# A change to a kernel

A Trainium2 kernel in raw Bass. Each change is traced through the code before it is run; then its result is given, and at the end why.

## The inputs

The reference program's inputs, by name, type and shape:

~~~text
L0_attn_x: float32 [1, 4096, 256]
L0_attn_Wq: float32 [256, 256]
L0_attn_bq: float32 [256]
L0_attn_Wk: float32 [2, 256, 256]
L0_attn_bk: float32 [2, 256]
L0_attn_Wv: float32 [2, 256, 256]
L0_attn_bv: float32 [2, 256]
L0_attn_Wo: float32 [256, 256]
L0_attn_bo: float32 [256]
L0_attn_ln_g: float32 [256]
L0_attn_ln_b: float32 [256]
L0_ffn_gate_w: float32 [256, 8]
L0_ffn_bias: float32 [8]
L0_ffn_up_w: float32 [8, 256, 1024]
L0_ffn_up_b: float32 [8, 1024]
L0_ffn_down_w: float32 [8, 1024, 256]
L0_ffn_down_b: float32 [8, 256]
L0_ffn_sw_up: float32 [256, 1024]
L0_ffn_sb_up: float32 [1024]
L0_ffn_sw_down: float32 [1024, 256]
L0_ffn_sb_down: float32 [256]
L0_c: float32 [1, 256]
L0_wmod: float32 [256, 1536]
~~~

## The kernel

This version passes the check below. Parts that the changes do not touch are left out, as marked.

~~~python
# ... lines 1 to 3 stand in the diff
ALU = mybir.AluOpType
ACT = mybir.ActivationFunctionType
F32 = mybir.dt.float32
F32R = mybir.dt.float32r
BF16 = mybir.dt.bfloat16
U32 = mybir.dt.uint32
I32 = mybir.dt.int32
AX = mybir.AxisListType
P = 128
N, C = 4096, 256
NT = N // P
TG = 4
NG = NT // TG
CK = C // P
HEADS, D = 16, 16
KV = 2
E, TOPK = 8, 2
INNER = 4 * C
MK = INNER // P
TR = 2 * P
REG = N + TR
# ... lines 25 to 31 left out
EPS_LN, EPS = 1e-5, 1e-6
HALF = 512
SRAW = 229312 - 2 * CK * INNER * 4
class Map:
    def __init__(self, nc, start):
        self.nc, self.at = nc, start
# ... lines 38 to 45 left out
def adaln_block(nc, x, Wq, bq, Wk, bk, Wv, bv, Wo, bo, ln_g, ln_b, gate_w, gate_b, up_w, up_b,
# ... lines 47 to 49 left out
    sem = lambda name: ctx.enter_context(nc.semaphore(name))
# ... lines 51 to 57 left out
    def wait(eng, semaphore, value):
        eng.wait_ge(semaphore, value)
        if not isinstance(value, int):
            eng.sem_inc(waited, 1)
# ... lines 62 to 77 stand in the diff
    one_f = keep("one_f", [P, P], F32)
    x_at = keep.at
    X = keep("X", [P, NT, C], F32)
    mv1 = keep("mv1", [P, NT, 2], F32)
    rs1 = keep("rs1", [P, 4, NT], F32)
    gate_a = keep("gate_a", [P, C], F32)
    scale_b = keep("scale_b", [P, C], F32)
    shift_b = keep("shift_b", [P, C], F32)
    gate_fb = keep("gate_fb", [P, C], F32)
    bo_row = keep("bo_row", [P, C], F32)
    sbd_row = keep("sbd_row", [P, C], F32)
    idt = keep("idt", [P, NT], U32)
# ... lines 90 to 96 stand in the diff
    etab = keep("etab", [P, ETL], I32)
    ktab = keep("ktab", [P, ETL], I32)
    stab = keep("stab", [P, ETL], I32)
    rtab = keep("rtab", [P, ETL], I32)
    ntab = keep("ntab", [P, ETL], I32)
    vtab = keep("vtab", [P, ETL - FULL], I32)
    ubias = keep("ubias", [P, E * MK], F32)
    phase = keep.at
    att = Map(nc, phase)
    su = att("su", [P, 2, CK, INNER], F32R)
# ... lines 107 to 114 stand in the diff
    bq_col = att("bq_col", [P, CK], F32)
    tri = att("tri", [P, P], BF16)
    one_b = att("one_b", [P, P], BF16)
    q_at = att.at
# ... lines 119 to 150 left out
    gw_raw = b1("gw_raw", [P, CK, E], F32)
# ... lines 152 to 159 left out
    sq_a = Map(nc, SRAW)("sq_a", [P, TG, CK, HALF], F32)
    b2 = Map(nc, after_q)
    q5 = b2("q5", [P, CK, HALF], F32)
    sq_c = b2("sq_c", [P, CK, HALF], F32)
    nq = b2("nq", [P, 2, NG * TG * HEADS], F32)
    square_of = lambda g: (sq_a[:, 3], sq_a[:, 2], ksq[:], sq_c[:], sq_a[:, 0], sq_a[:, 1], sq_a[:, 2], sq_a[:, 3])[g]
    DONE = 3
    NQ = TG * HEADS
# ... lines 168 to 176 left out
    c_col = b1("c_col", [P, CK], F32)
    c_act = b1("c_act", [P, CK], F32)
    s_col = b1("s_col", [P, CK], F32)
# ... lines 180 to 186 stand in the diff
    x_in = [sem(f"x_in{g}") for g in range(5)]
    x_of = (0, 1, 2, 3, 3, 4, 4, 4)
    (consts, c_silu, c_spread, mod_mm, mod_ok, wt_mm, wa_ok, w_hi1, w_lo1, kb_mm, kb_ok, qb_mm, qb_ok, pool0,
# ... lines 190 to 201 left out
    later = lambda g, n: not isinstance(g, int) or g >= n
# ... lines 203 to 207 left out
    with ExitStack() as mem, nc.Block(no_gpsimd_drain=True) as block:
# ... lines 209 to 212 left out
        def _(sp):
# ... lines 214 to 217 left out
            sp.dma_start(X[:, 0:TG], x_v[:, 0:TG]).then_inc(x_in[0], 16)
            sp.dma_start(bk_row[:], bk.rearrange("k c -> (k c)").partition_broadcast(P)).then_inc(ld_b, 16)
            sp.dma_start(bq_col[:], bq.rearrange("(k p) -> p k", p=P)).then_inc(ld_b, 16)
            for g in (1, 2):
                sp.dma_start(X[:, TG * g:TG * g + TG], x_v[:, TG * g:TG * g + TG]).then_inc(x_in[x_of[g]], 16)
# ... lines 223 to 225 left out
            for g in (3, 4):
                sp.dma_start(X[:, TG * g:TG * g + TG], x_v[:, TG * g:TG * g + TG]).then_inc(x_in[x_of[g]], 16)
# ... lines 228 to 234 stand in the diff
                (gw_raw[:], gate_w.rearrange("(k p) e -> p k e", p=P)),
                (ub_raw[:], up_b.rearrange("e (m p) -> (e m) p", p=P)),
            ):
                sp.dma_start(dst, src).then_inc(ld_row, 16)
            for g in range(5, NG):
                sp.dma_start(X[:, TG * g:TG * g + TG], x_v[:, TG * g:TG * g + TG]).then_inc(x_in[x_of[g]], 16)
# ... lines 241 to 246 left out
        def _(pool):
            step = [0]
            def link(ins):
                step[0] += 1
                ins.then_inc(pool0, 1)
                pool.wait_ge(pool0, step[0])
# ... lines 253 to 263 left out
            for k in range(CK):
                ins = nc.gpsimd.affine_select(out=eye2[:, k], in_=eye2[:, k], compare_op=ALU.not_equal, fill=1.0,
                                              base=P * k, pattern=[[-1, C]], channel_multiplier=1)
            link(ins)
            nc.gpsimd.memset(expo[:, 0], 0.5)
            nc.gpsimd.memset(expo[:, 1], -0.5).then_inc(consts, 1)
# ... lines 270 to 276 stand in the diff
                                         base=0, pattern=[[-D, P // D]], channel_multiplier=1))
            link(nc.gpsimd.affine_select(out=heads[:], in_=heads[:], compare_op=ALU.is_ge, fill=0.0,
                                         base=D - 1, pattern=[[D, P // D]], channel_multiplier=-1))
            bl = blocks[:].rearrange("p (h d) -> p h d", d=D)
            link(nc.gpsimd.affine_select(out=bl, in_=one_f[:].rearrange("p (h d) -> p h d", d=D),
                                         compare_op=ALU.is_ge, fill=0.0,
                                         base=0, pattern=[[-D, P // D], [0, D]], channel_multiplier=1))
            link(nc.gpsimd.affine_select(out=bl, in_=bl, compare_op=ALU.is_ge, fill=0.0,
                                         base=D - 1, pattern=[[D, P // D], [0, D]], channel_multiplier=-1))
            link(nc.gpsimd.iota(idt[:], [[1, NT]], base=0, channel_multiplier=NT))
            link(nc.gpsimd.iota(idb[:, :, 0:1], [[1, NT], [0, 1]], base=BIG, channel_multiplier=NT,
                                allow_small_or_imprecise_dtypes=True))
            link(nc.gpsimd.iota(idb[:, :, 1:2], [[2, NT], [0, 1]], base=1, channel_multiplier=2 * NT,
                                allow_small_or_imprecise_dtypes=True))
            link(nc.gpsimd.iota(iota_e[:], [[1, E]], base=0, channel_multiplier=0,
                                allow_small_or_imprecise_dtypes=True))
            link(nc.gpsimd.iota(reg_e[:], [[REG, E]], base=0, channel_multiplier=0,
# ... lines 294 to 301 stand in the diff
                nc.gpsimd.tensor_tensor(wA[:, 3 + i], wA[:, 3 + i], eye2[:], ALU.add).then_inc(v_eye, 1)
            rstd(2)
# ... lines 304 to 327 left out
            def split(n):
# ... lines 329 to 335 left out
                nc.gpsimd.tensor_tensor(w[:, 1], src, f32(w[:, 0]), ALU.subtract).then_inc(sw_lo, 1)
# ... lines 337 to 345 left out
        def _(act):
# ... lines 347 to 451 left out
            nc.scalar.activation(q5[:], qT[:, :, 0:HALF], ACT.Identity, bias=expo[:, 0, 0:1]).then_inc(q_pre, 1)
# ... lines 453 to 464 left out
        def _(pe):
# ... lines 466 to 557 left out
            def output():
                pe.wait_ge(row_cp, 1)
                weight(5, 0).then_inc(wo_mm, 1)
                pe.wait_ge(ld_row, 16 * N_ROW)
                pe.wait_ge(v_raw, 2)
                nc.tensor.transpose(psG[:, 2, 0:E * MK], ub_raw[:], ident[0:E * MK, 0:E * MK]).then_inc(ub_mm, 1)
# ... lines 564 to 645 left out
        def _(dve):
            def statistics(g):
                dve.wait_ge(x_in[x_of[g]], 16 * x_of.count(x_of[g]))
                for n in range(TG * g, TG * g + TG):
                    nc.vector.bn_stats(bn0[:, n], X[:, n]).then_inc(x_stat, 1)
# ... lines 651 to 667 left out
            nc.vector.tensor_copy(c_rows[:], c_act[:].unsqueeze(2).broadcast_to([P, CK, P])).then_inc(c_spread, 1)
# ... lines 669 to 674 left out
            nc.vector.tensor_copy(sa_rows[:], psG[:, 0, 0:CK].unsqueeze(2).broadcast_to([P, CK, P])).then_inc(mod_ok, 1)
# ... lines 676 to 699 left out
            def body(g, more):
# ... lines 701 to 705 left out
                def reduce(t):
                    dve.wait_ge(k_sq, TG * g + t + 1)
                    nc.vector.tensor_reduce(kss[:, t], ksq[:, t % 2].rearrange("p (h d) -> p h d", d=D),
                                            AX.X, ALU.add).then_inc(k_red, 1)
                n = [0]
                def link(ins):
                    n[0] += 1
                    ins.then_inc(k_inv, 1)
                    dve.wait_ge(k_inv, INVERSE * g + n[0])
# ... lines 715 to 718 left out
                if not g:
# ... lines 720 to 724 left out
                    dve.wait_ge(ld_row, 16 * N_ROW)
# ... lines 726 to 773 left out
            def chain(ins):
# ... lines 775 to 778 left out
            nc.vector.tensor_copy(nq[:, 0, 0:NQ], psT[:, 1, 0:NQ]).then_inc(nm_ev, 1)
# ... lines 780 to 803 left out
            nc.vector.tensor_copy(nq[:, 0, NQ:DONE * NQ], psT[:, 1, NQ:DONE * NQ]).then_inc(nm_ev, 1)
    oz = b2("oz", [P, TG, C], F32)
    bn2 = b2("bn2", [P, 2, TG, 6], F32)
    mv2 = b2("mv2", [P, 2, TG, 2], F32)
# ... lines 808 to 814 stand in the diff
    ghi = b2("ghi", [P, 3, HALF], F32R)
    glo = b2("glo", [P, 3, HALF], F32R)
# ... lines 817 to 837 stand in the diff
    ntl = b2("ntl", [P, E], F32)
    used = b2("used", [P, E], F32)
# ... lines 840 to 848 left out
    tcmp = gej[:].rearrange("p j e -> p (j e)")[:, 0:E * NT // 2].rearrange("p (e t) -> p e t", e=E)
    tabf = b2("tabf", [P, 4, ETL], F32)
    pari = b2("pari", [P, ETL], I32)
    cap = b2("cap", [P, E], F32)
# ... lines 853 to 876 left out
    def load_rows(sp, row, u):
        sp.dma_start(hin[:, u], hs[bass.ds(row, TR), 0:C].rearrange("(h p) c -> p h c", p=P)).then_inc(h_in[u], 16)
    def load_tails(sp, row, u):
        sp.dma_start(meta[:, u], hs[bass.ds(row, TR), C:ROW].rearrange("(h p) c -> p h c", p=P)).then_inc(m_in[u], 16)
    up_v = up_w.rearrange("e (k p) n -> e p k n", p=P)
    down_v = down_w.rearrange("e (k p) n -> e p k n", p=P)
    def weights(sp, e):
        sp.dma_start(raw_up[:], up_v[bass.ds(e, 1)].rearrange("a p k n -> p (a k) n")).then_inc(up_in, 16)
        sp.dma_start(raw_dn[:], down_v[bass.ds(e, 1)].rearrange("a p k n -> p (a k) n")).then_inc(dn_in, 16)
    def split_hi(act, n, s, which=(0, 1), halves=(0, 1)):
# ... lines 887 to 893 left out
    def split_lo(dve, n, s, which=(0, 1), halves=(0, 1)):
        for i in which:
            src = (raw_up, raw_dn)[i][:].rearrange("p k n -> p (k n)")
            hi, lo = [(wup, wdn)[i][s][:, a].rearrange("p k n -> p (k n)") for a in range(2)]
            for h in halves:
                at = slice(h * W // 2, (h + 1) * W // 2)
                dve.wait_ge(w_hi, 4 * n + 2 * i + h + 1)
                ins = nc.vector.tensor_tensor(lo[:, at], src[:, at], f32(hi[:, at]), ALU.subtract)
            if halves[-1] == 1:
# ... lines 903 to 912 stand in the diff
        body(1, 1, True, True)
        body(2, 0, True, True)
# ... lines 915 to 919 left out
    PASSES = ((0, 0), (0, 1), (1, 0))
    psY = ctx.enter_context(nc.psum_tensor("psY", [P, 2, HALF], F32))
    with ExitStack() as mem, nc.Block(no_gpsimd_drain=True) as block:
        psU = mem.enter_context(nc.psum_tensor("psU", [P, 2, HALF], F32))
# ... lines 924 to 930 stand in the diff
        def _(pe):
            def body(g, q, att_on, ffn_on):
                f, r = g - 1, 1 - q
                first = isinstance(g, int) and g == 0
# ... lines 935 to 950 left out
                def outs(h):
                    if not h:
                        pe.wait_ge(q_pre, g + 1)
                    if later(g, 1):
                        pe.wait_ge(th_lo, 2 * g) if h else pe.wait_ge(x_ev, 2 * g - 1)
# ... lines 956 to 961 left out
                def turn_z(k):
                    pe.wait_ge(zo_ok, TG * g + TG)
                    if later(g, 1):
                        pe.wait_ge(th_lo, 2 * g - 1 + k)
# ... lines 966 to 968 left out
                def attend(h):
                    if not h:
                        pe.wait_ge(o_ev, 2 * g + 1)
                        pe.wait_ge(tz_lo, 2 * g + 2)
# ... lines 973 to 980 left out
                    mm.then_inc(a_mm, 1)
                def turn_h(k):
                    pe.wait_ge(h2_ok, TG * g + TG)
                    pe.wait_ge(x_ev, 2 * g + 2)
                    for t in range(TG):
                        mm = nc.tensor.transpose(psZ[:, k, t * P:(t + 1) * P], h2[:, q, t, k * P:(k + 1) * P], ident[:])
                    mm.then_inc(th_mm, 1)
                def gate():
                    pe.wait_ge(th_lo, 2 * f + 2)
                    if later(f, 1):
                        pe.wait_ge(u_g, MK * f)
                    else:
# ... lines 993 to 1001 stand in the diff
                    wait(pe, gt_cp, f + 1)
# ... lines 1003 to 1010 stand in the diff
                    nc.tensor.matmul(psM[:, RANK:RANK + TG * E], tri[:], ohb[:].rearrange("p t e -> p (t e)"),
                                     start=True, stop=False, skip_group_check=True)
# ... lines 1013 to 1020 left out
                    mm.then_inc(rt_mm, 1)
                def up(m):
                    if later(f, 1) or m >= 2:
                        pe.wait_ge(u_g, MK * f + m - 1)
                    if m == 0:
                        pe.wait_ge(th_lo, 2 * f + 2)
# ... lines 1027 to 1065 left out
                if isinstance(g, int) and g == 1:
                    pe.wait_ge(gt_ev, 1)
# ... lines 1068 to 1103 left out
        def _(act):
            def body(g, q, att_on, ffn_on):
# ... lines 1106 to 1109 left out
                def gelu(m):
# ... lines 1111 to 1113 left out
                    nc.scalar.activation(gf[:, m % 2], psU[:, m % 2], ACT.Gelu, bias=sbu[:, m:m + 1]).then_inc(u_g, 1)
# ... lines 1115 to 1118 left out
                def query(n, o):
                    act.wait_ge(q_mm, CK * n + o + 1)
                    nc.scalar.activation(qT[:, o, HALF * n:HALF * n + HALF], (psU, psY)[n - LATER][:, o], ACT.Silu,
                                         bias=bq_col[:, o:o + 1]).then_inc(q_silu, 1)
                def square(n):
                    act.wait_ge(q_silu, CK * n + CK)
# ... lines 1125 to 1135 stand in the diff
                            split_hi(act, 0, 0, (0,), (m - 5,))
# ... lines 1137 to 1143 stand in the diff
                if first:
                    query(LATER, 0)
                if att_on:
# ... lines 1147 to 1172 left out
        def _(dve):
            def body(g, q, att_on, ffn_on):
                f, r = g - 1, 1 - q
                def tile(t):
                    return X[:, bass.ds(TG * g + t, 1), :].rearrange("p a c -> p (a c)")
                def norm_read(lo, hi):
# ... lines 1179 to 1187 stand in the diff
                    inv = nq[:, 1, bass.ds(NQ * g + 2 * h * HEADS, 2 * HEADS)].unsqueeze(2).broadcast_to([P, 2 * HEADS, D])
                    nc.vector.tensor_tensor(oz[:, 2 * h:2 * h + 2].rearrange("p t (h d) -> p (t h) d", d=D),
                                            out_bank[h].rearrange("p (h d) -> p h d", d=D), inv, ALU.mult
                                            ).then_inc(o_ev, 1)
                def out_stats(h):
                    wait(dve, o_ev, 2 * g + h + 1)
                    for t in (2 * h, 2 * h + 1):
                        nc.vector.bn_stats(bn2[:, 0, t], oz[:, t]).then_inc(self2, 1)
# ... lines 1196 to 1198 left out
                def out_norm():
                    dve.wait_ge(rstd2, 2 * g + 1)
                    for t in range(TG):
                        nc.vector.tensor_scalar(oz[:, t], oz[:, t], mv2[:, 0, t, 0:1], rs2[:, 0, 1, t:t + 1],
                                                ALU.subtract, ALU.mult).then_inc(zo_ok, 1)
                def low_z(k):
                    dve.wait_ge(tz_hi, 2 * g + k + 1)
                    nc.vector.tensor_tensor(zT[:, 1, k], psZ[:, k], f32(zT[:, 0, k]), ALU.subtract).then_inc(tz_lo, 1)
                def x_read(h):
                    dve.wait_ge(a_mm, 2 * g + h + 1)
                    dve.wait_ge(xb_ok, 16 * g + 16)
                    pair = X[:, bass.ds(TG * g + 2 * h, 2), :].rearrange("p t c -> p (t c)")
                    nc.vector.tensor_tensor(pair, sum_bank[h], pair, ALU.add).then_inc(x_ev, 1)
                    wait(dve, x_ev, 2 * g + h + 1)
                    for t in (2 * h, 2 * h + 1):
                        nc.vector.bn_stats(bn2[:, 1, t], tile(t)).then_inc(self2, 1)
# ... lines 1215 to 1224 stand in the diff
                def x_norm():
# ... lines 1226 to 1232 stand in the diff
                                                       ALU.mult, ALU.add).then_inc(h2_ok, 1)
                def low_h(k):
                    dve.wait_ge(th_hi, 2 * g + k + 1)
                    nc.vector.tensor_tensor(h2T[:, q, 1, k], psZ[:, k], f32(h2T[:, q, 0, k]), ALU.subtract
                                            ).then_inc(th_lo, 1)
                def low_g(m):
                    if ffn_on:
                        dve.wait_ge(u_hi, MK * f + m + 1)
                        nc.vector.tensor_tensor(glo[:, m % 3], gf[:, m % 2], f32(ghi[:, m % 3]), ALU.subtract
                                                ).then_inc(u_lo, 1)
                ROUTE = 20
                n = [0]
# ... lines 1245 to 1304 stand in the diff
                    dve.wait_ge(d_mm, MK * f + MK)
                    if later(f, 1):
                        dve.wait_ge(sh_st, 16 * f)
                    for h in range(2):
                        nc.vector.scalar_tensor_tensor(sh[:, 2 * h:2 * h + 2],
                                                       psY[:, h].rearrange("p (t c) -> p t c", c=C), 0.1,
                                                       sbd_row[:].unsqueeze(1).broadcast_to([P, 2, C]),
                                                       ALU.mult, ALU.add).then_inc(sh_ev, 1)
                if not att_on:
# ... lines 1314 to 1320 stand in the diff
                    place()
                    low_g(1)
                    low_g(2)
                    dve.wait_ge(rt_dve, ROUTE * NG)
# ... lines 1325 to 1332 left out
                    low_g(6)
                    table_slots()
                    low_g(7)
# ... lines 1336 to 1380 stand in the diff
                ins.then_inc(rq_ok, 1)
                dve.wait_ge(rq_ok, nn[0])
            tn = [0]
            def link(ins):
                tn[0] += 1
                ins.then_inc(tb_d, 1)
                dve.wait_ge(tb_d, tn[0])
# ... lines 1388 to 1394 stand in the diff
                link(nc.vector.tensor_tensor(gecm[:], io_t[:].unsqueeze(2).broadcast_to([P, ETL, E]), per_tile(tend[:]),
                                             ALU.is_ge))
                last = gecm[:, :, 0:E - 1]
# ... lines 1398 to 1404 stand in the diff
                link(nc.vector.tensor_reduce(nxt[:], tsel[:], AX.X, ALU.add))
                link(nc.vector.scalar_tensor_tensor(nxt[:], nxt[:], float(E), nxt[:], ALU.is_lt, ALU.mult))
                link(nc.vector.tensor_tensor(nxt[:], nxt[:], used[:], ALU.mult))
# ... lines 1408 to 1415 left out
            def table_spans():
                last = gecm[:, :, 0:E - 1]
                link(nc.vector.tensor_scalar(jump[:], ntl[:], -float(TR), float(REG), ALU.mult, ALU.add))
# ... lines 1419 to 1425 stand in the diff
                last = gecm[:, :, 0:E - 1]
                link(nc.vector.tensor_tensor(gej[:, :, 0:E - 1], last, per_tile(dcap[:, 0:E - 1]), ALU.mult))
                link(nc.vector.tensor_reduce(tabf[:, 1], gej[:, :, 0:E - 1], AX.X, ALU.add))
                link(nc.vector.scalar_tensor_tensor(tabf[:, 1], tabf[:, 1], cap[:, 0:1], nomf[:], ALU.add, ALU.min))
# ... lines 1430 to 1442 left out
            pf_ok = sem("pf_ok")
            staggered(dve, body)
        @block.gpsimd
        def _(pool):
            def body(g, q, att_on, ffn_on):
                f, r = g - 1, 1 - q
                def rstd(i):
# ... lines 1450 to 1452 left out
                    nc.gpsimd.tensor_tensor(rs2[:, i, 1], rs2[:, i, 0], expo[:, 1, 0:TG], ALU.pow).then_inc(rstd2, 1)
                def bias(g):
                    xg = X[:, bass.ds(TG * g, TG), :]
                    pool.dma_start(xg, bo_row[:].unsqueeze(1).broadcast_to([P, TG, C]), accum_op=ALU.add
                                   ).then_inc(xb_ok, 16)
                def scatter():
                    if isinstance(f, int) and f == 0:
                        pool.wait_ge(pad_st, 16 * E)
                    wait(pool, pos_ok, f + 1)
# ... lines 1462 to 1478 stand in the diff
                n[0] += 1
                ins.then_inc(tb_pool, 1)
                wait(pool, tb_pool, n[0])
            link(nc.gpsimd.iota(io_t[:], [[1, ETL]], base=0, channel_multiplier=0,
                                allow_small_or_imprecise_dtypes=True))
            link(nc.gpsimd.iota(io_k[:], [[0, E], [TR, NT // 2]], base=0, channel_multiplier=0,
                                allow_small_or_imprecise_dtypes=True))
# ... lines 1486 to 1495 left out
        def _(sp):
            sp.wait_ge(tb_c, 1)
            for e in range(E):
                sp.dma_start(hs[e * REG:e * REG + TR, :].rearrange("(h p) c -> p h c", p=P),
                             prow[:].unsqueeze(1).broadcast_to([P, 2, ROW])).then_inc(pad_st, 16)
# ... lines 1501 to 1503 left out
            for f in range(NG - 1):
                sp.wait_ge(sh_ev, 2 * f + 2)
                sp.dma_start(shd_v[:, bass.ds(TG * f, TG), :], sh[:]).then_inc(sh_st, 16)
                sp.wait_ge(x_ev, 2 * f + 2)
                sp.dma_start(xr_v[:, bass.ds(TG * f, TG), :], X[:, bass.ds(TG * f, TG), :]).then_inc(x_st, 16)
            sp.wait_ge(x_ev, 2 * NG)
            sp.dma_start(xr_v[:, TG * (NG - 1):NT, :], X[:, TG * (NG - 1):NT, :]).then_inc(x_st, 16)
# ... lines 1511 to 1514 left out
            sp.wait_ge(scat, 16 * TG * TOPK * NG)
# ... lines 1516 to 1540 left out
    MC = MK // 2
    def tiles(eng, body, last=None):
# ... lines 1543 to 1563 left out
    with ExitStack() as mem, nc.Block(no_gpsimd_drain=True) as block:
        psU = mem.enter_context(nc.psum_tensor("psUp", [P, MC, HALF], F32))
# ... lines 1566 to 1568 left out
        def _(sp):
# ... lines 1570 to 1597 left out
            sp.dma_start(shd_v[:, TG * (NG - 1):NT, :], sh[:]).then_inc(sh_st, 16)
            sp.dma_start(dbias[:], down_b.partition_broadcast(P)).then_inc(db_in, 16)
# ... lines 1600 to 1665 left out
        def _(act):
# ... lines 1667 to 1678 left out
            def chunk(j, u, e, c):
# ... lines 1680 to 1682 left out
                for m in range(2):
                    nc.scalar.activation(gu[:, c % 2, m], psU[:, c, m * TR:(m + 1) * TR], ACT.Gelu,
                                         bias=ubias[:, bass.ds(e * MK + 2 * c + m, 1)]).then_inc(eu_g, 1)
# ... lines 1686 to 1701 left out
            def last(j):
# ... lines 1703 to 1723 left out
        def _(dve):
# ... lines 1725 to 1731 left out
            def low(j, u):
                dve.wait_ge(ht_hi, j + 1)
                nc.vector.tensor_tensor(eT[:, u, 1].rearrange("p k n -> p (k n)"), psH[:],
                                        f32(eT[:, u, 0].rearrange("p k n -> p (k n)")), ALU.subtract).then_inc(ht_lo, 1)
            def low_g(j, u, c):
                dve.wait_ge(eu_hi, MC * j + c + 1)
                nc.vector.tensor_tensor(gTl[:, u, 2 * c:2 * c + 2], gu[:, c % 2],
                                        f32(gTh[:, u, 2 * c:2 * c + 2]), ALU.subtract).then_inc(eu_lo, 1)
            def targets(j, u, i):
# ... lines 1741 to 1744 left out
                tok, half, hi = [meta[:, u, :, n:n + 1].rearrange("p h a -> p (h a)") for n in (E + 1, E + 2, E + 3)]
                nc.vector.scalar_tensor_tensor(own[:], hi, nomf[:, bass.ds(j, 1)], hi, ALU.is_ge, ALU.mult).then_inc(ix_c, 1)
# ... lines 1747 to 1750 left out
                nc.vector.scalar_tensor_tensor(widx[:, u], sec[:], float(BIG), half, ALU.mult, ALU.add).then_inc(ix_ok, 1)
                nc.vector.scalar_tensor_tensor(oidx[:, u], sec[:], -float(BIG), tok, ALU.mult, ALU.add).then_inc(ix_ok, 1)
            def result(j, u, e):
# ... lines 1754 to 1756 left out
                nc.vector.tensor_tensor(yc[:], psE[:, u].rearrange("p (h c) -> p h c", c=C),
                                        dbias[:, bass.ds(e, 1), :].broadcast_to([P, 2, C]), ALU.add).then_inc(ey_ev, 1)
# ... lines 1759 to 1797 left out
            def last(j):
# ... lines 1799 to 1836 left out
        def _(pool):
# ... lines 1838 to 1851 left out
            def body(j, u, more, i):
# ... lines 1853 to 1855 left out
                for h in range(2):
                    first = bass.IndirectOffsetOnAxis(ap=widx[:, u, h:h + 1], axis=0)
# ... lines 1858 to 1869 left out
            def last(j):
# ... lines 1871 to 1873 left out
            nc.gpsimd.iota(iota_h[:], [[P, 2]], base=0, channel_multiplier=1,
                           allow_small_or_imprecise_dtypes=True).then_inc(io_ok, 1)
# ... lines 1876 to 1899 left out
~~~

## The check

Each version is built for the chip and then run in the instruction-level simulator with its race detector on. The run must end, and the outputs must be finite and agree with the reference within bounds. A version can fail by a data race, a semaphore race, a deadlock, NaN or inf, wrong values, a read of memory that it has not written, or a refusal by the build. The simulator fills memory that was never written with NaN and refuses most reads of bytes that still belong to an earlier tile. The race detector takes semaphore waits and drains, with what follows from them, as order. Queue order serves between TensorE's matmuls and transposes, except in the row-tile case below; on another engine it does not order a compute instruction's write after an earlier compute instruction's read, whatever the distance. It also counts as data races, when nothing orders them, two engines on one PSUM bank and 32-partition quadrant, reads included; two matmuls from different row tiles of one tiling mode into one bank and quadrant; and two Pool instructions in which different Q7 cores both read or both write the same 16 partitions, the cores being counted from each operand's start partition. A wait on an engine's compute instruction covers its earlier compute instructions. Most reads of SBUF or PSUM bytes last written under another tensor's name are refused, padding included.

## Change 1, to the kernel above

~~~diff
--- before.py
+++ after.py
@@ -1,3 +1,4 @@
+import math
 from contextlib import ExitStack
 import concourse.bass as bass
 from concourse import mybir
@@ -62,16 +63,18 @@
     def inverse_guess(link, y, x, t):
         link(nc.vector.tensor_scalar(t.bitcast(I32), x.bitcast(I32), 1, None, ALU.logical_shift_right))
         link(nc.vector.tensor_scalar(y.bitcast(I32), t.bitcast(I32), -1.0, float(0x5F3759DF), ALU.mult, ALU.add))
-    def inverse_step(link, y, x, t, n):
+    def inverse_slope(link, y, x, t):
         link(nc.vector.tensor_tensor(t, y, y, ALU.mult))
         link(nc.vector.scalar_tensor_tensor(t, x, -0.5, t, ALU.mult, ALU.mult))
+    def inverse_move(link, y, t, n):
         if n == 2:
             link(nc.vector.scalar_tensor_tensor(t, y, -EPS, t, ALU.mult, ALU.add))
         link(nc.vector.scalar_tensor_tensor(y, t, 1.5, y, ALU.add, ALU.mult))
     def inverse_norm(link, y, x, t):
         inverse_guess(link, y, x, t)
         for n in range(3):
-            inverse_step(link, y, x, t, n)
+            inverse_slope(link, y, x, t)
+            inverse_move(link, y, t, n)
     INVERSE = 12
     keep = Map(nc, -(-nc.sbuf_base // 64) * 64)
     ident = keep("ident", [P, P], F32)
@@ -90,7 +93,8 @@
     idb = keep("idb", [P, NT, 2], F32)
     rowf = keep("rowf", [P, ETL], F32)
     nomf = keep("nomf", [P, ETL], F32)
-    run = keep("run", [P, E], F32)
+    runs = keep("runs", [P, 2, E], F32)
+    run = runs[:, 0]
     expo = keep("expo", [P, 2, 128], F32)
     iota_e = keep("iota_e", [P, E], F32)
     reg_e = keep("reg_e", [P, E], F32)
@@ -107,8 +111,8 @@
     sd = att("sd", [P, 2, MK, C], F32R)
     wo_at = att.at
     wo = att("wo", [P, 2, CK, C], F32R)
-    gw = att("gw", [P, 2, CK, E], F32R)
-    gb_row = att("gb_row", [P, E], F32)
+    gw = att("gw", [P, CK, 2, E], F32R)
+    gb_col = att("gb_col", [P, 1], F32)
     sbu = att("sbu", [P, MK], F32)
     state = att("state", [P, CK, P], F32)
     heads = att("heads", [P, P // D], F32)
@@ -180,7 +184,7 @@
     sa_col = b1("sa_col", [P, CK], F32)
     sa_rows = b1("sa_rows", [P, CK, P], F32)
     assert b1.at <= SRAW, (b1.at, SRAW)
-    N_ROW = 9
+    N_ROW = 10
     ld_c, ld_ma, ld_mb, ld_b, ld_row, ld_sh, ld_v = [sem(n) for n in (
         "ld_c", "ld_ma", "ld_mb", "ld_b", "ld_row", "ld_sh", "ld_v")]
     ld_w = [sem(f"ld_w{i}") for i in range(3)]
@@ -228,7 +232,8 @@
             for dst, src in (
                 (bv_row[:], bv.rearrange("k c -> (k c)").partition_broadcast(P)),
                 (bo_row[:], bo.partition_broadcast(P)), (sbd_row[:], sb_down.partition_broadcast(P)),
-                (gb_row[:], gate_b.partition_broadcast(P)),
+                (gb_col[0:E], gate_b.rearrange("(e a) -> e a", a=1)),
+                (gb_col[E:2 * E], gate_b.rearrange("(e a) -> e a", a=1)),
                 (lng_col[:], ln_g.rearrange("(k p) -> p k", p=P)),
                 (lnb_col[:], ln_b.rearrange("(k p) -> p k", p=P)),
                 (sbu[:], sb_up.rearrange("(k p) -> p k", p=P)),
@@ -270,7 +275,8 @@
             rstd(0)
             nc.gpsimd.memset(one_b[:], 1.0)
             link(nc.gpsimd.memset(one_f[:], 1.0))
-            nc.gpsimd.memset(run[:], 0.0)
+            nc.gpsimd.memset(run, 0.0)
+            nc.gpsimd.iota(runs[:, 1], [[REG, E]], base=0, channel_multiplier=0, allow_small_or_imprecise_dtypes=True)
             link(nc.gpsimd.affine_select(out=tri[:], in_=one_b[:], compare_op=ALU.is_gt, fill=0.0, base=0,
                                          pattern=[[1, P]], channel_multiplier=-1))
             link(nc.gpsimd.affine_select(out=heads[:], in_=one_f[:, :P // D], compare_op=ALU.is_ge, fill=0.0,
@@ -294,8 +300,9 @@
                                 allow_small_or_imprecise_dtypes=True))
             rstd(1)
             pool.wait_ge(ld_row, 16 * N_ROW)
-            link(nc.gpsimd.tensor_copy(gw[:, 0], gw_raw[:]))
-            nc.gpsimd.tensor_tensor(gw[:, 1], gw_raw[:], f32(gw[:, 0]), ALU.subtract)
+            link(nc.gpsimd.tensor_copy(gw[:, :, 0], gw_raw[:]))
+            nc.gpsimd.tensor_tensor(gw[:, :, 1], gw_raw[:], f32(gw[:, :, 0]), ALU.subtract)
+            nc.gpsimd.tensor_scalar(gb_col[0:2 * E], gb_col[0:2 * E], 0.5, None, ALU.mult)
             nc.gpsimd.tensor_scalar(sbd_row[:], sbd_row[:], 0.1, None, ALU.mult)
             for i in range(KV):
                 pool.wait_ge(v_raw, i + 1)
@@ -808,7 +815,7 @@
     rs2 = b2("rs2", [P, 2, 2, TG], F32)
     zT = b2("zT", [P, 2, CK, HALF], F32R)
     z2 = b2("z2", [P, TG, C], F32)
-    lgT = z2[0:E, 0:HALF // C].rearrange("e a c -> e (a c)")
+    lgT = z2[0:2 * E, 0:HALF // C].rearrange("e a c -> e (a c)")
     assert b2.at <= late_at, (b2.at, late_at)
     b2 = Map(nc, late_at)
     gf = b2("gf", [P, 2, HALF], F32)
@@ -817,21 +824,24 @@
     assert b2.at >= late_end, (b2.at, late_end)
     h2 = b2("h2", [P, 2, TG, ROW], F32)
     lg = b2("lg", [P, TG, E], F32)
-    sc = b2("sc", [P, TG, E], F32)
+    ex = b2("ex", [P, TOPK, TG], F32)
+    sc = b2("sc", [P, TOPK, TG], F32)
+    inv_e = b2("inv_e", [P, TOPK, TG], F32)
     h2T = b2("h2T", [P, 2, 2, CK, HALF], F32R)
     sh = b2("sh", [P, TG, C], F32)
     mx = b2("mx", [P, TG, E], F32)
     ix = b2("ix", [P, TG, E], U32)
-    ixf = b2("ixf", [P, TG, TOPK], F32)
+    ixf = b2("ixf", [P, TOPK, TG], F32)
     oh = b2("oh", [P, TOPK, TG, E], F32)
     ohb = b2("ohb", [P, TG, E], BF16)
     rk = b2("rk", [P, TG, E], F32)
-    rk2 = b2("rk2", [P, TG, E], F32)
-    pf = b2("pf", [P, TG, TOPK], F32)
-    post = b2("post", [P, 2, TG, TOPK], U32)
+    rk2 = b2("rk2", [P, TOPK, TG, E], F32)
+    pf = b2("pf", [P, TOPK, TG], F32)
+    post = b2("post", [P, 2, TOPK, TG], U32)
+    sg = b2("sg", [P, TOPK, TG], F32)
     dn = b2("dn", [P, 2, TG], F32)
-    wt = b2("wt", [P, TG, TOPK], F32)
-    wd = b2("wd", [P, 2, TG, E], F32)
+    wt = b2("wt", [P, TOPK, TG], F32)
+    wd = b2("wd", [P, TOPK, TG, E], F32)
     io_t = b2("io_t", [P, ETL], F32)
     io_v = b2("io_v", [P, ETL - FULL], F32)
     io_k = b2("io_k", [P, E, NT // 2], F32)
@@ -903,10 +913,10 @@
                 ins.then_inc(w_ok, 1)
     names = ("o_mm", "o_ev", "stat2", "self2", "rse2",
              "rstd2", "zo_ok", "tz_mm", "tz_hi", "tz_lo", "xb_ok", "a_mm", "x_ev", "z2_ok", "h2_set", "h2_ok",
-             "th_mm", "th_hi", "th_lo", "gt_row", "gt_cp", "gt_mm", "gt_ev", "gt_sc", "rt_dve", "rt_oh", "rt_mm", "pos_ok",
+             "th_mm", "th_hi", "th_lo", "gt_row", "gt_cp", "gt_mm", "gt_ev", "mx_ok", "ex_ok", "sg_ok", "rt_dve", "rt_oh", "rt_mm", "pos_ok",
              "scat", "u_mm", "u_g", "u_hi", "u_lo", "d_mm", "sh_ev", "sh_st", "x_st", "zero_st")
     (o_mm, o_ev, stat2, self2, rse2, rstd2, zo_ok, tz_mm, tz_hi,
-     tz_lo, xb_ok, a_mm, x_ev, z2_ok, h2_set, h2_ok, th_mm, th_hi, th_lo, gt_row, gt_cp, gt_mm, gt_ev, gt_sc, rt_dve, rt_oh,
+     tz_lo, xb_ok, a_mm, x_ev, z2_ok, h2_set, h2_ok, th_mm, th_hi, th_lo, gt_row, gt_cp, gt_mm, gt_ev, mx_ok, ex_ok, sg_ok, rt_dve, rt_oh,
      rt_mm, pos_ok, scat, u_mm, u_g, u_hi, u_lo, d_mm, sh_ev, sh_st, x_st, zero_st) = [sem(n) for n in names]
     def staggered(eng, body):
         body(0, 0, True, False)
@@ -924,7 +934,7 @@
         psZ = mem.enter_context(nc.psum_tensor("psZ", [P, 2, HALF], F32))
         psO = mem.enter_context(nc.psum_tensor("psO", [P, HALF], F32))
         psM = mem.enter_context(nc.psum_tensor("psM", [P, HALF], F32))
-        GATE, RANK, TOTAL = 64, 96, 128
+        GATE, RANK, TOTAL = 64, 128, 160
         out_bank = (psO[:], psZ[:, 0])
         sum_bank = (psO[:], psZ[:, 1])
         @block.tensor
@@ -993,9 +1003,9 @@
                         pe.wait_ge(q_silu, CK * NG)
                     n = 0
                     for k in range(CK):
-                        for a, b in PASSES:
-                            mm = nc.tensor.matmul(psU[0:E, 1], gw[:, b, k], h2T[:, r, a, k],
-                                                  start=(n == 0), stop=(n == 5))
+                        for a in range(2):
+                            mm = nc.tensor.matmul(psU[0:2 * E, 1], gw[:, k].rearrange("p b e -> p (b e)"), h2T[:, r, a, k],
+                                                  start=(n == 0), stop=(n == 2 * CK - 1))
                             n += 1
                     mm.then_inc(gt_row, 1)
                 def turn_gate():
@@ -1003,8 +1013,8 @@
                     if isinstance(f, int) and f == 0:
                         pe.wait_ge(nm_ev, 2)
                     for t in range(TG):
-                        mm = nc.tensor.transpose(psM[:, GATE + t * E:GATE + (t + 1) * E],
-                                                 lgT[:, t * P:(t + 1) * P], ident[0:E, 0:E])
+                        mm = nc.tensor.transpose(psM[:, GATE + t * 2 * E:GATE + (t + 1) * 2 * E],
+                                                 lgT[:, t * P:(t + 1) * P], ident[0:2 * E, 0:2 * E])
                     mm.then_inc(gt_mm, 1)
                 def rank():
                     pe.wait_ge(rt_oh, f + 1)
@@ -1125,11 +1135,7 @@
                     nc.scalar.activation(square_of(n), qT[:, :, HALF * n:HALF * n + HALF], ACT.Square,
                                          bias=expo[:, 0, 0:1]).then_inc(sq_ok, 1)
                 first = isinstance(g, int) and g == 0
-                def score():
-                    act.wait_ge(gt_ev, f + 1)
-                    nc.scalar.activation(sc[:], lg[:], ACT.Sigmoid).then_inc(gt_sc, 1)
                 if not att_on:
-                    score()
                     for m in range(MK):
                         gelu(m)
                         if m in (5, 6):
@@ -1137,7 +1143,6 @@
                     return
                 if ffn_on:
                     gelu(0)
-                    score()
                     gelu(1)
                     gelu(2)
                     gelu(3)
@@ -1179,9 +1184,15 @@
                     dve.wait_ge(nm_mm, hi)
                     nc.vector.tensor_copy(nq[:, 0, lo * NQ:hi * NQ], psM[:, lo * NQ:hi * NQ]).then_inc(nm_ev, 1)
                     dve.wait_ge(nm_ev, 3)
-                def norms_inverse(lo, hi):
+                def norms_guess(lo, hi):
                     at = slice(lo * NQ, hi * NQ)
-                    inverse_norm(chain, nq[:, 1, at], nq[:, 0, at], oz[:].rearrange("p t c -> p (t c)")[:, at])
+                    inverse_guess(chain, nq[:, 1, at], nq[:, 0, at], spare[lo][:, 0:(hi - lo) * NQ])
+                def norms_slope(lo, hi):
+                    at = slice(lo * NQ, hi * NQ)
+                    inverse_slope(chain, nq[:, 1, at], nq[:, 0, at], spare[lo][:, 0:(hi - lo) * NQ])
+                def norms_move(n, lo, hi):
+                    at = slice(lo * NQ, hi * NQ)
+                    inverse_move(chain, nq[:, 1, at], spare[lo][:, 0:(hi - lo) * NQ], n)
                 first = isinstance(g, int) and g == 0
                 def out_read(h):
                     dve.wait_ge(o_mm, 2 * g + h + 1)
@@ -1215,10 +1226,10 @@
                     for t in (2 * h, 2 * h + 1):
                         wait(dve, self2, 8 * g + TG + t + 1)
                         nc.vector.bn_aggr(mv2[:, 1, t], bn2[:, 1, t]).then_inc(stat2, 1)
-                def x_mean():
-                    if later(g, 1):
+                def x_mean(h):
+                    if later(g, 1) and not h:
                         dve.wait_ge(h2_ok, TG * g)
-                    for t in range(TG):
+                    for t in (2 * h, 2 * h + 1):
                         wait(dve, stat2, 8 * g + TG + t + 1)
                         nc.vector.scalar_tensor_tensor(z2[:, t], tile(t), mv2[:, 1, t, 0:1], scale_b[:],
                                                        ALU.subtract, ALU.mult).then_inc(z2_ok, 1)
@@ -1226,7 +1237,6 @@
                     dve.wait_ge(rstd2, 2 * g + 2)
                     if later(g, 2):
                         dve.wait_ge(th_mm, 2 * g - 2)
-                        dve.wait_ge(scat, 16 * TG * TOPK * (g - 1))
                     for t in range(TG):
                         wait(dve, z2_ok, TG * g + t + 1)
                         nc.vector.scalar_tensor_tensor(h2[:, q, t, 0:C], z2[:, t], rs2[:, 1, 1, t:t + 1], shift_b[:],
@@ -1245,60 +1255,68 @@
                 def step(ins):
                     n[0] += 1
                     ins.then_inc(rt_dve, 1)
+                def settled():
                     wait(dve, rt_dve, ROUTE * f + n[0])
                 def gate_copy():
                     dve.wait_ge(gt_row, f + 1)
                     dve.wait_ge(h2_ok, TG * f + TG)
-                    nc.vector.tensor_copy(lgT, psU[0:E, 1]).then_inc(gt_cp, 1)
+                    nc.vector.tensor_scalar(lgT, psU[0:2 * E, 1], gb_col[0:2 * E, 0:1], None, ALU.add).then_inc(gt_cp, 1)
                 def gate_read():
                     dve.wait_ge(gt_mm, f + 1)
-                    nc.vector.tensor_tensor(lg[:], psM[:, GATE:GATE + TG * E].rearrange("p (t e) -> p t e", e=E),
-                                            gb_row[:].unsqueeze(1).broadcast_to([P, TG, E]), ALU.add
-                                            ).then_inc(gt_ev, 1)
-                def best():
-                    wait(dve, gt_sc, f + 1)
+                    parts = psM[:, GATE:GATE + TG * 2 * E].rearrange("p (t b e) -> p t b e", b=2, e=E)
+                    nc.vector.tensor_reduce(lg[:], parts.rearrange("p t b e -> p t e b"), AX.X, ALU.add).then_inc(gt_ev, 1)
+                def tops():
+                    wait(dve, gt_ev, f + 1)
                     for t in range(TG):
-                        step(nc.vector.max(mx[:, t], sc[:, t]))
+                        step(nc.vector.max(mx[:, t], lg[:, t]))
+                    settled()
+                    nc.vector.sem_inc(mx_ok, 1)
+                def places():
                     for t in range(TG):
-                        step(nc.vector.max_index(ix[:, t], mx[:, t], sc[:, t]))
-                def choose():
-                    choose_two()
-                    choose_rest()
+                        step(nc.vector.max_index(ix[:, t], mx[:, t], lg[:, t]))
                 def choose_two():
-                    step(nc.vector.tensor_copy(ixf[:], ix[:, :, 0:TOPK]))
-                    for k in range(TOPK):
-                        step(nc.vector.tensor_tensor(oh[:, k], iota_e[:].unsqueeze(1).broadcast_to([P, TG, E]),
-                                                     ixf[:, :, k:k + 1].broadcast_to([P, TG, E]), ALU.is_equal))
+                    settled()
+                    step(nc.vector.tensor_copy(ixf[:], ix[:, :, 0:TOPK].rearrange("p t k -> p k t")))
+                    settled()
+                    step(nc.vector.tensor_tensor(oh[:], iota_e[:].unsqueeze(1).unsqueeze(1).broadcast_to([P, TOPK, TG, E]),
+                                                 ixf[:].unsqueeze(3).broadcast_to([P, TOPK, TG, E]), ALU.is_equal))
+                    settled()
                     nc.vector.tensor_tensor(ohb[:], oh[:, 0], oh[:, 1], ALU.add).then_inc(rt_oh, 1)
                 def choose_rest():
-                    step(nc.vector.tensor_tensor(dn[:, 0], mx[:, :, 0], mx[:, :, 1], ALU.add))
-                    step(nc.vector.tensor_scalar(dn[:, 0], dn[:, 0], EPS, None, ALU.add))
+                    wait(dve, sg_ok, f + 1)
+                    step(nc.vector.reciprocal(sg[:], sc[:]))
+                    settled()
+                    step(nc.vector.scalar_tensor_tensor(dn[:, 0], sg[:, 0], EPS, sg[:, 1], ALU.add, ALU.add))
+                    settled()
                     step(nc.vector.reciprocal(dn[:, 1], dn[:, 0]))
-                    step(nc.vector.scalar_tensor_tensor(wt[:], mx[:, :, 0:TOPK], 0.1,
-                                                        dn[:, 1].unsqueeze(2).broadcast_to([P, TG, TOPK]),
+                    settled()
+                    step(nc.vector.scalar_tensor_tensor(wt[:], sg[:], 0.1, dn[:, 1].unsqueeze(1).broadcast_to([P, TOPK, TG]),
                                                         ALU.mult, ALU.mult))
                     if isinstance(f, int) and f == 0:
                         dve.wait_ge(h2_set, 1)
-                    for k in range(TOPK):
-                        last = nc.vector.tensor_tensor(wd[:, k], oh[:, k], wt[:, :, k:k + 1].broadcast_to([P, TG, E]),
-                                                       ALU.mult)
-                    step(last)
-                    nc.vector.tensor_tensor(h2[:, r, :, C + 1:C + 1 + E], wd[:, 0], wd[:, 1], ALU.add)
                     nc.vector.tensor_copy(h2[:, r, :, C:C + 1].bitcast(U32), idt[:, bass.ds(TG * f, TG)].unsqueeze(2))
                     nc.vector.tensor_copy(h2[:, r, :, C + E + 1:C + E + 3], idb[:, bass.ds(TG * f, TG)])
+                    settled()
+                    step(nc.vector.tensor_tensor(wd[:], oh[:], wt[:].unsqueeze(3).broadcast_to([P, TOPK, TG, E]), ALU.mult))
+                    settled()
+                    nc.vector.tensor_tensor(h2[:, r, :, C + 1:C + 1 + E], wd[:, 0], wd[:, 1], ALU.add)
                 def place():
                     dve.wait_ge(rt_mm, f + 1)
+                    if later(f, 1):
+                        dve.wait_ge(scat, 16 * TG * TOPK * f)
                     step(nc.vector.tensor_tensor(rk[:], psM[:, RANK:RANK + TG * E].rearrange("p (t e) -> p t e", e=E),
-                                                 run[:].unsqueeze(1).broadcast_to([P, TG, E]), ALU.add))
-                    step(nc.vector.tensor_tensor(rk[:], rk[:], reg_e[:].unsqueeze(1).broadcast_to([P, TG, E]), ALU.add))
-                    step(nc.vector.tensor_tensor(run[:], psM[:, TOTAL:TOTAL + E], run[:], ALU.add))
-                    for k in range(TOPK):
-                        nc.vector.tensor_tensor(rk2[:], rk[:], oh[:, k], ALU.mult).then_inc(pf_ok, 1)
-                        dve.wait_ge(pf_ok, 2 * TOPK * f + 2 * k + 1)
-                        nc.vector.tensor_reduce(pf[:, :, k], rk2[:], AX.X, ALU.add).then_inc(pf_ok, 1)
-                        dve.wait_ge(pf_ok, 2 * TOPK * f + 2 * k + 2)
-                    nc.vector.tensor_tensor(h2[:, r, :, C + E + 3:C + E + 4], pf[:, :, 0:1], pf[:, :, 1:2], ALU.max)
+                                                 runs[:, 1:2].broadcast_to([P, TG, E]), ALU.add))
+                    settled()
+                    step(nc.vector.tensor_tensor(rk2[:], oh[:], rk[:].unsqueeze(1).broadcast_to([P, TOPK, TG, E]), ALU.mult))
+                    step(nc.vector.tensor_tensor(runs[:], runs[:], psM[:, TOTAL:TOTAL + E].unsqueeze(1).broadcast_to([P, 2, E]),
+                                                 ALU.add))
+                    settled()
+                    step(nc.vector.tensor_reduce(pf[:], rk2[:], AX.X, ALU.add))
+                    settled()
+                    nc.vector.tensor_tensor(h2[:, r, :, C + E + 3:C + E + 4], pf[:, 0].unsqueeze(2), pf[:, 1].unsqueeze(2),
+                                            ALU.max)
                     step(nc.vector.tensor_copy(post[:, r], pf[:]))
+                    settled()
                     assert n[0] == ROUTE
                     nc.vector.sem_inc(pos_ok, 1)
                 def shared_read(f):
@@ -1314,7 +1332,8 @@
                     gate_copy()
                     shared_read(f - 1)
                     gate_read()
-                    best()
+                    tops()
+                    places()
                     choose_two()
                     low_g(0)
                     choose_rest()
@@ -1336,45 +1355,70 @@
                     table_next()
                     split_lo(dve, 0, 0, (0,), (1,))
                     return
+                second = isinstance(g, int) and g == 1
+                third = isinstance(g, int) and g == 2
+                if first:
+                    norms_guess(1, 3)
                 out_read(0)
                 if ffn_on:
                     gate_copy()
                 out_stats(0)
+                if first:
+                    norms_slope(1, 3)
+                    norms_move(0, 1, 3)
                 if ffn_on:
                     gate_read()
                     if later(f, 1):
                         shared_read(f - 1)
+                low_g(0)
                 out_read(1)
-                low_g(0)
                 out_stats(1)
+                if first:
+                    norms_slope(1, 3)
+                    norms_move(1, 1, 3)
+                low_g(1)
                 if ffn_on:
-                    best()
-                low_g(1)
-                if isinstance(g, int) and g == 1:
+                    tops()
+                if second:
                     norm_read(3, NG)
+                if third:
+                    norms_slope(3, NG)
                 out_norm()
                 low_g(2)
+                if first:
+                    norms_slope(1, 3)
+                    norms_move(2, 1, 3)
+                if ffn_on:
+                    places()
+                if second:
+                    norms_guess(3, NG)
+                    norms_slope(3, NG)
+                    norms_move(0, 3, NG)
+                    norms_slope(3, NG)
+                if third:
+                    norms_move(2, 3, NG)
                 low_z(0)
                 low_z(1)
-                if first:
-                    norms_inverse(1, 3)
                 low_g(3)
                 if ffn_on:
-                    choose()
+                    choose_two()
+                    choose_rest()
                 x_read(0)
                 low_g(4)
+                x_mean(0)
+                if second:
+                    norms_move(1, 3, NG)
                 x_read(1)
-                x_mean()
+                x_mean(1)
                 low_g(5)
-                low_g(6)
-                x_norm()
-                low_g(7)
                 if ffn_on:
                     place()
+                x_norm()
+                low_g(6)
+                low_g(7)
                 low_h(0)
                 low_h(1)
-                if isinstance(g, int) and g in (1, 2):
-                    norms_inverse(*((3, 5), (5, NG))[g - 1])
+            spare = {1: sh[:].rearrange("p t c -> p (t c)"), 3: sq_a[:, 0].rearrange("p k n -> p (k n)")}
             nn = [INVERSE]
             def chain(ins):
                 nn[0] += 1
@@ -1388,7 +1432,7 @@
             per_tile = lambda a: a.unsqueeze(1).broadcast_to([P, ETL, a.shape[-1]])
             def table_experts():
                 dve.wait_ge(tb_c, 1)
-                link(nc.vector.tensor_tensor(tcmp, run[:].unsqueeze(2).broadcast_to([P, E, NT // 2]), io_k[:], ALU.is_gt))
+                link(nc.vector.tensor_tensor(tcmp, run.unsqueeze(2).broadcast_to([P, E, NT // 2]), io_k[:], ALU.is_gt))
                 link(nc.vector.tensor_reduce(ntl[:], tcmp, AX.X, ALU.add))
                 link(nc.vector.tensor_tensor(tsel[:], upto[:], ntl[:].unsqueeze(1).broadcast_to([P, E, E]), ALU.mult))
                 link(nc.vector.tensor_reduce(tend[:], tsel[:], AX.X, ALU.add))
@@ -1398,7 +1442,7 @@
                 link(nc.vector.tensor_reduce(tabf[:, 0], last, AX.X, ALU.add))
                 nc.vector.tensor_copy(etab[:], tabf[:, 0]).then_inc(tab_ok, 1)
             def table_used():
-                link(nc.vector.tensor_scalar(used[:], run[:], 0.0, None, ALU.is_gt))
+                link(nc.vector.tensor_scalar(used[:], run, 0.0, None, ALU.is_gt))
                 link(nc.vector.tensor_tensor(tbeg[:], tend[:], ntl[:], ALU.subtract))
                 link(nc.vector.tensor_tensor(tsel[:], tend[:].unsqueeze(2).broadcast_to([P, E, E]),
                                              tend[:].unsqueeze(1).broadcast_to([P, E, E]), ALU.is_ge))
@@ -1419,7 +1463,7 @@
                 link(nc.vector.tensor_tensor(gej[:, :, 0:E - 1], last, per_tile(jump[:, 0:E - 1]), ALU.mult))
                 link(nc.vector.tensor_reduce(tabf[:, 2], gej[:, :, 0:E - 1], AX.X, ALU.add))
                 link(nc.vector.scalar_tensor_tensor(nomf[:], io_t[:], float(TR), tabf[:, 2], ALU.mult, ALU.add))
-                link(nc.vector.tensor_scalar(cap[:], run[:], -float(TR), 0.0, ALU.add, ALU.max))
+                link(nc.vector.tensor_scalar(cap[:], run, -float(TR), 0.0, ALU.add, ALU.max))
                 link(nc.vector.tensor_tensor(cap[:], cap[:], reg_e[:], ALU.add))
                 link(nc.vector.tensor_tensor(dcap[:, 0:E - 1], cap[:, 1:E], cap[:, 0:E - 1], ALU.subtract))
             def table_rows():
@@ -1462,17 +1506,27 @@
                     for t in range(TG):
                         for k in range(TOPK):
                             nc.gpsimd.indirect_dma_start(
-                                out=hs[:, :], out_offset=bass.IndirectOffsetOnAxis(ap=post[:, r, t, k:k + 1], axis=0),
+                                out=hs[:, :], out_offset=bass.IndirectOffsetOnAxis(ap=post[:, r, k, t:t + 1], axis=0),
                                 in_=h2[:, r, t], in_offset=None).then_inc(scat, 16)
+                def growth():
+                    wait(pool, mx_ok, f + 1)
+                    nc.gpsimd.tensor_tensor(ex[:], inv_e[:], mx[:, :, 0:TOPK].rearrange("p t k -> p k t"), ALU.pow
+                                            ).then_inc(ex_ok, 1)
+                    wait(pool, ex_ok, f + 1)
+                    nc.gpsimd.tensor_scalar(sc[:], ex[:], 1.0, None, ALU.add).then_inc(sg_ok, 1)
                 if att_on:
                     if isinstance(g, int) and g == 0:
                         bias(0)
                     rstd(0)
+                if ffn_on:
+                    growth()
+                if att_on:
                     rstd(1)
                 if att_on and not (isinstance(g, int) and g == NG - 1):
                     bias(g + 1)
                 if ffn_on:
                     scatter()
+            nc.gpsimd.memset(inv_e[:], float(math.exp(-1.0)))
             nc.gpsimd.memset(h2[:, :, :, C:ROW], 0.0).then_inc(h2_set, 1)
             n = [0]
             def link(ins):
~~~

### Trace

1. Hunks in order.
- Helpers: `inverse_step` becomes `inverse_slope` and `inverse_move`; `import math`.
- Buffers: `run` becomes `runs[:, 0]`, with `runs[:, 1]` new; `gw` becomes [P, CK, 2, E]; `gb_row` becomes `gb_col`.
- `N_ROW` goes 9 to 10, with two `gb_col` loads.
- Pool setup: iota into `runs[:, 1]`, new `gw` split, `gb_col` halved.
- `lgT` takes 16 partitions; `ex`, `sc`, `inv_e`, `sg` appear or are reshaped; k-major `ixf`, `pf`, `post`, `wt`, `rk2`.
- Semaphores: `gt_sc` goes; `mx_ok`, `ex_ok`, `sg_ok` come.
- psM: RANK 96 to 128, TOTAL 128 to 160.
- PE: gate matmul with M=16, four trips; 16-row transposes.
- ACT: `score` removed.
- DVE: norms split in stages with `spare`, `x_mean(h)`, `settled`, the `scat` wait moved, reordered body.
- Pool: `growth`, `inv_e` memset.

2. Loads. The list holds bv, bo, sbd, gb, gb, lng, lnb, sbu, gw_raw, ub_raw: 10 transfers, equal to `N_ROW`. `gb_col` rows 0..7 and 8..15 are both written before `pool.wait_ge(ld_row, 16 * N_ROW)`, and then multiplied by 0.5. The two half biases sum to one.

3. Gate arithmetic. `gw[:, k]` flattened gives 16 stationary columns, hi then lo. For k=0,1 and a=0,1 the trips are n=0..3; start at 0, stop at `2 * CK - 1` = 3. Rows 0..7 hold the hi weight times both token parts, rows 8..15 the lo weight. `gate_copy` adds the half bias, the transposes write 16 columns per tile, and the reduce over b adds the halves. It is complete and includes the lo·lo term.

4. Does the wider gate collide in psM? Gate 64..127, rank 128..159, total 160..167. `norm_read(3, NG)` reads 3·64=192 to 511. All are disjoint. As to the bank, `turn_gate` waits `gt_cp, f + 1`, which DVE increments after the previous `place`; PE waits `gt_ev, 1` in body 1; `place` waits `rt_mm`. No open pair remains on the printed lines.

5. `lgT` sits in z2 tiles 0 and 1. `gate_copy` waits `h2_ok, TG * f + TG`, so the old z2 is consumed. `x_mean(0)` rewrites z2 after `gate_read` waited `gt_mm`. Its statistics wait at t=0,1 is `8g+5`, `8g+6`, and `x_read(0)` issues those two `bn_aggr`. No wait ahead of its increment.

6. ROUTE count: tops 4, places 4, choose_two 2 (`ixf`, `oh`), choose_rest 5 (`sg`, `dn0`, `dn1`, `wt`, `wd`), place 5 (`rk`, `rk2`, `runs`, `pf`, `post`). Sum 20 = ROUTE. For f=0 the last wait is 20, f=3 gives 80, f=7 gives 160, and `rt_dve, ROUTE * NG` is 160.

7. Are same-engine dependencies still waited now that `step` does not wait? max to max_index: `settled()` in `tops`. ix to ixf, ixf to oh, oh to ohb: one each. sg to dn0 to dn1 to wt to wd to the h2 sum: one each. rk to rk2; rk reads `runs[:, 1]` before `runs` is rewritten, with a `settled()` between. rk2 to pf to the max and `post`: settled. The max into h2 has no increment, but `post`'s wait covers earlier instructions before `sem_inc(pos_ok, 1)`. The h2 sum is covered by `place`'s first `settled()`.

8. The removed `scat` wait. In body g, `x_norm` writes `h2[:, q]`, last scattered as group g-2, whose count is 128·(g-1). `place` now waits `16 * TG * TOPK * f` = 128·(g-1) and stands earlier in the body: g=2 gives 128, g=7 gives 768. Are the tails in `choose_rest`, before `place`, exposed? They write `h2[:, r]`, last scattered as group g-3, covered by body g-1's wait of 128·(g-2). `post[:, r]` is written after the wait. Closed.

9. `growth`. The `inv_e` memset precedes the linked iotas; `wait(pool, tb_pool, n[0])` covers it before the bodies if those begin in the left-out lines after it. mx is finished by `settled()` before `mx_ok`. The power e^-1 to the logit gives e^-l; sc = 1+e^-l; the DVE reciprocal gives the sigmoid. Reuse: the next pow needs `mx_ok, f + 1`, issued after DVE took `sg_ok`, so ex, sc and mx are free. Logit order equals sigmoid order. GpSimd touches only SBUF here, as the Trainium skill's PSUM page requires.

10. Can `growth` deadlock with `rstd`? Pool does rstd(0), growth, rstd(1). DVE issues out_stats(1) before `tops`, waits rstd(0) in out_norm, `sg_ok` in choose_rest, and rstd(1) only in x_norm. Same order, no cycle. The last body has only growth and scatter.

11. Norm stages. Instructions per set: 2 + 3·2 + 1+1+2 = 12; sequence slope, move 0, slope, move 1, slope, move 2 in both sets. The set (3, NG) spans bodies 1 and 2, both Python integers, and finishes before `out_read` in body 3. Set (1,3) finishes in body 0. Scratch widths are 128 of 1024 and 320 of 1024. `sh` is first written by `shared_read` in body 2, after the (1,3) set. `sq_a[:, 0]` holds square 4; `norm_read(3, NG)` waits `nm_mm, NG`, after its PE reads. Whether an expert weight load could reach that region during body 1 lies in left-out lines of the SP program.

12. The first `norms_guess` reads nq copied last in the former block. The block boundary drains DVE (only the Pool drain is disabled by name), so a drain orders it.

13. Reordering. `low_g(0)` before `out_read(1)` and `low_g(1)` before `tops` delay only `o_ev` and `mx_ok`; `turn_z` needs `zo_ok`, which already followed both. `place` now precedes `x_norm`, `low_g(6)` and `low_g(7)`. Could PE's `rank` stand behind `turn_h` or behind a down step needing those? The PE call order is left out; `rank` itself waits only on `rt_oh`, issued earlier, and the last body places before `low_g(1)`. No printed line makes the cycle.

14. ACT without `score`: `gelu` has its own waits, and DVE waits `gt_ev` itself. psM is not read by ACT here. Operand shapes with three free dims collapse for `oh`, `ixf`, `wt`; the gate reduce keeps three, within the four step/count pairs the Trainium skill's SBUF page gives an operand. Growth of the late map is +256 bytes (-128+192+128+64, each buffer rounded up to 64), small.

15. Weighing. No certain fault was found. The residual risks are the unseen PE position of `rank` (a hang) and the scratch in `sq_a` (a race). The riskiest new access is `x_norm` writing `h2[:, q]` without its own wait, closed by `dve.wait_ge(scat, 16 * TG * TOPK * f)` in the earlier `place`. The forecast is a pass.

Verdict before the run: it passes the check (chance of passing: 76 in 100).

### Result

The version passed the check. It also gave the right result on a Trainium2 chip.

## Why change 1 passed

A near version failed with a semaphore race:

~~~text
SemaphoreRace: Pool (I-5579) increments semaphore 222:scat from 128 to 144 and is not ordered after DVE (I-4546)'s wait for it >= 128, which can be met by Pool (I-5541) (incremented it to 16), Pool (I-5544) (incremented it to 32), Pool (I-5547) (incremented it to 48), Pool (I-5550) (incremented it to 64), Pool (I-5553) (incremented it to 80), Pool (I-5556) (incremented it to 96), Pool (I-5559) (incremented it to 112), Pool (I-5562) (incremented it to 128) and also by Pool (I-5544) (incremented it to 32), Pool (I-5547) (incremented it to 48), Pool (I-5550) (incremented it to 64), Pool (I-5553) (incremented it to 80), Pool (I-5556) (incremented it to 96), Pool (I-5559) (incremented it to 112), [cut]
~~~

From that version to this one:

~~~diff
--- before.py
+++ after.py
@@ -1238,5 +1238,4 @@
                     if later(g, 2):
                         dve.wait_ge(th_mm, 2 * g - 2)
-                        dve.wait_ge(scat, 16 * TG * TOPK * (g - 1))
                     for t in range(TG):
                         wait(dve, z2_ok, TG * g + t + 1)
@@ -1304,4 +1303,6 @@
                 def place():
                     dve.wait_ge(rt_mm, f + 1)
+                    if later(f, 1):
+                        dve.wait_ge(scat, 16 * TG * TOPK * f)
                     step(nc.vector.tensor_tensor(rk[:], psM[:, RANK:RANK + TG * E].rearrange("p (t e) -> p t e", e=E),
                                                  runs[:, 1:2].broadcast_to([P, TG, E]), ALU.add))
~~~

The delicate point is where DVE waits on `scat`. `place()` now runs before `x_norm()`, and it ends in `nc.vector.sem_inc(pos_ok, 1)`, which Pool's `scatter` awaits with `wait(pool, pos_ok, f + 1)`. Each group adds `16 * TG * TOPK` = 128 to `scat`.

In the near version `dve.wait_ge(scat, 16 * TG * TOPK * (g - 1))` stood in `x_norm`, after that release. In body 2 (f=1) it asks for 128. Pool could already be scattering group 1, so the step from 128 to 144 (I-5579) is not ordered after DVE's wait (I-4546), and different increments can meet it. That is the message; that the pair belongs to body 2 is likely, from the value 128.

Here the same threshold, `16 * TG * TOPK * f` with f = g-1, is awaited at the start of `place`, before `pos_ok` rises. Group f's increments therefore all follow the wait. Memory stays protected: `post[:, r]` and `h2[:, q]` are written after it, and 128·(g-1) covers group g-2, the last scattered from `h2[:, q]`.

The rule, that an increment which a wait did not count must be ordered after the wait or after the increments that the wait counted, fits the check and the message.

The trace in hindsight. Step 8 decided it: it quotes the moved wait and counts 128 at g=2 and 768 at g=7, which recount correctly. It closes only the memory hazard, though. It never asks whether `scat` increments of group f could overtake the wait now that `place` precedes `x_norm`, which is exactly what the near version got wrong.

ROUTE recounts to 20 and the late map's growth to 256 bytes.

Step 12 guessed that a block boundary drains DVE. Step 9 (start of the Pool bodies), step 11 (weight loads near `sq_a`) and step 13 (PE position of `rank`) rested on left-out lines. The pass settles these doubts for the simulator; the chip run adds a right result, not a proof of ordering.

To carry over. When a stage that releases another engine's semaphore increments is moved earlier, check that this engine's waits on that semaphore still come before the release, or that the released increments are ordered after those the waits count, and not only that the buffers are free.
